# A change to a kernel

A Trainium2 kernel in Tile for eight cores. Each change is traced through the code before it is run; then its result is given, and at the end why.

## The inputs

From the reference program:

~~~python
kernel_name = 'mk_vit_tower_postln_d1_tok_img512_r4_b3beee'
~~~

The reference program's inputs, by name, type and shape, before any split over the cores:

~~~text
x: bfloat16 [128, 64, 64, 3]
L0_tok_conv_w: bfloat16 [16, 16, 15, 128]
L0_tok_conv_b: bfloat16 [128]
L0_tok_gamma: bfloat16 [128]
L0_tok_beta: bfloat16 [128]
L0_tok_dense_w: bfloat16 [128, 128]
L0_tok_dense_b: bfloat16 [128]
L0_attn_w_qkv: bfloat16 [384, 128]
L0_attn_w_o: bfloat16 [128, 128]
L0_ffn_Wr: bfloat16 [128, 4]
L0_ffn_br: bfloat16 [4]
L0_ffn_Wgate: bfloat16 [4, 128, 4]
L0_ffn_bgate: bfloat16 [4, 4]
L0_ffn_W1: bfloat16 [16, 128, 512]
L0_ffn_W3: bfloat16 [16, 128, 512]
L0_ffn_W2: bfloat16 [16, 512, 128]
~~~

## The kernel

This version passes the check below.

~~~python
from concourse import mybir
BF = mybir.dt.bfloat16
F16 = mybir.dt.float16
F32 = mybir.dt.float32
I32 = mybir.dt.int32
ALU = mybir.AluOpType
ACT = mybir.ActivationFunctionType
AX = mybir.AxisListType
def _tap(name, ap):
    pass
def input_shard_spec():
    return {"x": (("core_a", "core_b", "hbm"), None, None, None)}
def _compute(tc, ins, mine, sb, ps, done):
    nc = tc.nc
    V, S, G, T = nc.vector, nc.scalar, nc.gpsimd, nc.tensor
    def sbt(shape, dt, name):
        return sb.tile(shape, dt, name=name)
    x = ins["x"]
    cw4 = ins["L0_tok_conv_w"]
    cwh = cw4[:].rearrange("(h i) j s d -> h (i j) (s d)", h=2)
    X = sbt([128, 8 * 192], BF, "X")
    wt = sbt([128, 5, 2, 384], BF, "wt")
    wh = sbt([128, 2, 128], BF, "wh")
    Xr = sbt([128, 192], BF, "Xr")
    Xh = sbt([128, 4, 2, 64], BF, "Xh")
    warm = sbt([128, 128], BF, "warm")
    ident = sbt([128, 128], F32, "ident")
    tiny = sbt([128, 4], F32, "tiny")
    V.memset(ident[:], 1.0)
    V.memset(warm[:], 0.0)
    V.memset(wt[96:128, 3, 1, :], 0.0)
    V.memset(wt[0:32, 4, 0, :], 0.0)
    V.memset(wt[96:128, 1, :, :], 0.0)
    V.memset(wt[0:1, 2, :, :], 0.0)
    V.memset(wh[:], 0.0)
    V.memset(Xr[:], 0.0)
    V.memset(tiny[:], -0.5)
    nhalf = tiny[:, 0:1]
    V.memset(Xh[:], 0.0)
    V.memset(Xh[0:64, :, 0, 48:49], 1.0)
    def wide(n):
        return warm[:].unsqueeze(1).broadcast_to([128, n, 128])
    xh = x[:].rearrange("b (p h i) w c -> h (b p) (i w c)", p=4, h=2)
    xrow = x[:].rearrange("b i w c -> (b i) (w c)")
    def cslice(rows, cols):
        return cwh[:, rows, cols].rearrange("h p f -> p h f")
    nc.sync.dma_start(out=X[0:64, :], in_=xh[0])
    nc.scalar.dma_start(out=X[64:128, :], in_=xh[1])
    nc.sync.dma_start(out=wt[:, 0, :, :], in_=cslice(slice(0, 128), slice(0, 384)))
    nc.scalar.dma_start(out=wt[0:112, 3, :, :], in_=cslice(slice(16, 128), slice(1152, 1536)))
    nc.sync.dma_start(out=wt[16:128, 4, :, :], in_=cslice(slice(0, 112), slice(1536, 1920)))
    nc.scalar.dma_start(out=wt[0:112, 1, :, :], in_=cslice(slice(1, 113), slice(384, 768)))
    nc.sync.dma_start(out=wt[112:128, 3, 0, :], in_=cwh[1, 0:16, 1152:1536])
    nc.sync.dma_start(out=wt[0:16, 4, 1, :], in_=cwh[0, 112:128, 1536:1920])
    nc.sync.dma_start(out=wt[16:128, 2, :, :], in_=cslice(slice(15, 127), slice(768, 1152)))
    nc.sync.dma_start(out=wt[112:127, 1, :, :], in_=cslice(slice(113, 128), slice(384, 768)))
    nc.sync.dma_start(out=wt[1:16, 2, :, :], in_=cslice(slice(0, 15), slice(768, 1152)))
    qkvb = sbt([128, 3, 128], BF, "qkvb")
    nc.sync.dma_start(out=qkvb[:], in_=ins["L0_attn_w_qkv"][:].rearrange("(s o) i -> o s i", s=3))
    dwb = sbt([128, 128], BF, "dwb")
    nc.sync.dma_start(out=dwb[:], in_=ins["L0_tok_dense_w"][:])
    colb = sbt([128, 4], BF, "colb")
    for i, n in enumerate(("L0_tok_gamma", "L0_tok_beta", "L0_tok_dense_b")):
        nc.sync.dma_start(out=colb[:, i:i + 1], in_=ins[n][:].unsqueeze(1))
    wob = sbt([128, 128], BF, "wob")
    nc.sync.dma_start(out=wob[:], in_=ins["L0_attn_w_o"][:])
    wrb = sbt([128, 20], BF, "wrb")
    nc.sync.dma_start(out=wrb[:, 0:4], in_=ins["L0_ffn_Wr"][:])
    nc.sync.dma_start(out=wrb[:, 4:20].rearrange("d (g e) -> d g e", g=4), in_=ins["L0_ffn_Wgate"][:].rearrange("g d e -> d g e"))
    rbb = sbt([128, 20], BF, "rbb")
    nc.sync.dma_start(out=rbb[:, 0:4], in_=ins["L0_ffn_br"][:].unsqueeze(0).broadcast_to([128, 4]))
    nc.sync.dma_start(out=rbb[:, 4:20], in_=ins["L0_ffn_bgate"][:].rearrange("g e -> (g e)").unsqueeze(0).broadcast_to([128, 16]))
    w1 = sbt([128, 16, 512], BF, "w1")
    w3 = sbt([128, 16, 512], BF, "w3")
    w2 = sbt([128, 16, 512], BF, "w2")
    for q in range(4):
        e = slice(4 * q, 4 * q + 4)
        nc.sync.dma_start(out=w1[:, e, :], in_=ins["L0_ffn_W1"][e].rearrange("e p h -> p e h"))
        nc.sync.dma_start(out=w3[:, e, :], in_=ins["L0_ffn_W3"][e].rearrange("e p h -> p e h"))
        nc.sync.dma_start(out=w2[:, e, :], in_=ins["L0_ffn_W2"][e].rearrange("e (p k) d -> p e (k d)", k=4))
    S.activation(tiny[:, 1:2], tiny[:, 0:1], ACT.Exp)
    pi = sbt([128, 3], I32, "pi")
    G.iota(pi[:, 0:1], pattern=[[0, 1]], base=0, channel_multiplier=1)
    G.affine_select(out=ident[:], in_=ident[:], pattern=[[-1, 128]], compare_op=ALU.is_equal, fill=0.0, base=0, channel_multiplier=1)
    hm = sbt([128, 8, 16], F16, "hm")
    G.memset(hm[:], 1.0)
    G.affine_select(out=hm[:], in_=hm[:], pattern=[[-16, 8], [0, 16]], compare_op=ALU.is_ge, fill=0.0, base=0, channel_multiplier=1)
    G.affine_select(out=hm[:], in_=hm[:], pattern=[[16, 8], [0, 16]], compare_op=ALU.is_ge, fill=0.0, base=15, channel_multiplier=-1)
    nc.gpsimd.dma_start(out=Xr[1:64, :], in_=xrow[15:15 + 16 * 63:16, :])
    nc.gpsimd.dma_start(out=Xr[64:127, :], in_=xrow[16:16 + 16 * 63:16, :])
    for h in range(2):
        nc.gpsimd.dma_start(out=wh[64:112, h, :], in_=cw4[15 * h, :, 9 + 3 * h:12 + 3 * h, :])
    for h in range(2):
        nc.gpsimd.dma_start(out=wh[0:24, h, :], in_=cw4[h * 8:h * 8 + 8, 0, 3:6, :])
        nc.gpsimd.dma_start(out=wh[24:48, h, :], in_=cw4[h * 8:h * 8 + 8, 15, 6:9, :])
    nc.gpsimd.dma_start(out=wh[48:49, 0, :], in_=ins["L0_tok_conv_b"][:].unsqueeze(0))
    avg = sbt([128, 128], F32, "avg")
    G.memset(avg[:], 1.0 / 128)
    vx = sbt([128, 2, 2, 4, 96], F16, "vx")
    G.memset(vx[:], 0.0)
    hm32 = sbt([128, 8, 16], F32, "hm32")
    G.tensor_copy(hm32[:], hm[:])
    dq = sbt([128, 16], F32, "dq")
    def cols(ap):
        return ap.rearrange("p g (b r) -> p g b r", b=2)[:, :, :, 0:16]
    def win(ap, h):
        return ap[:, h // 2, 32 * (h % 2):32 * (h % 2) + 32]
    idb = sbt([128, 128], BF, "idb")
    V.tensor_copy(idb[:], ident[:])
    idh = sbt([128, 128], F16, "idh")
    pm = sbt([128, 4], F32, "pm")
    V.tensor_scalar(out=pi[:, 1:2], in0=pi[:, 0:1], scalar1=3, scalar2=None, op0=ALU.bitwise_and)
    V.tensor_scalar(out=pi[:, 2:3], in0=pi[:, 0:1], scalar1=15, scalar2=None, op0=ALU.bitwise_and)
    pf = sbt([128, 2], F32, "pf")
    V.tensor_copy(pf[:], pi[:, 1:3])
    V.tensor_scalar(out=pm[:, 0:1], in0=pf[:, 0:1], scalar1=0.5, scalar2=None, op0=ALU.is_gt)
    V.tensor_scalar(out=pm[:, 1:2], in0=pf[:, 0:1], scalar1=2.5, scalar2=None, op0=ALU.is_lt)
    V.tensor_scalar(out=pm[:, 2:3], in0=pf[:, 1:2], scalar1=14.5, scalar2=None, op0=ALU.is_lt)
    V.tensor_scalar(out=pm[:, 3:4], in0=pf[:, 1:2], scalar1=0.5, scalar2=None, op0=ALU.is_gt)
    wps = ps.tile([128, 512], F32, name="wps", tag="a")
    for _ in range(7):
        T.matmul(wps[:], warm[:], wide(4), start=True, stop=True)
    X4 = X[:].rearrange("p (i w c) -> p i w c", i=8, w=64)
    Xp = sbt([128, 4, 3, 128], BF, "Xp")
    for c in (0, 1, 2):
        dst = Xp[:, :, c, :].rearrange("p x (i j) -> p i x j", i=8)
        src = X4[:, :, :, c].rearrange("p i (x j) -> p i x j", x=4)
        (S.copy if c == 2 else V.tensor_copy)(dst, src)
    xT = sbt([128, 4, 2, 256], BF, "xT")
    def flip(c, bank, eng):
        xp = ps.tile([128, 4, 2, 64], BF, name="xp", tag=bank)
        for px in range(4):
            src = Xp[:, px, c, :] if c < 3 else Xh[:, px].rearrange("p a k -> p (a k)")
            T.transpose(xp[:, px].rearrange("k h b -> k (h b)"), src, idb[:])
        dst = xT[:, c].rearrange("k h (b x) -> k x h b", x=4)
        (V.tensor_copy if eng is V else S.copy)(dst, xp[:])
    flip(0, "e", V)
    flip(1, "f", S)
    flip(2, "g", V)
    V.tensor_copy(Xh[:, 1:4, 0, 0:24].rearrange("p x (i c) -> p x i c", c=3), X4[:, :, 15:63:16, :].rearrange("p i w c -> p w i c"))
    V.tensor_copy(Xh[:, 0:3, 0, 24:48].rearrange("p x (i c) -> p x i c", c=3), X4[:, :, 16:64:16, :].rearrange("p i w c -> p w i c"))
    for r in range(2):
        pr = slice(64 * r, 64 * r + 64)
        V.tensor_scalar(
            out=Xh[pr, :, 1, 0:48], in0=Xr[pr, :].rearrange("p (x k) -> p x k", x=4),
            scalar1=pm[pr, r:r + 1], scalar2=None, op0=ALU.mult)
    for s in (1, 2):
        V.tensor_scalar(out=wt[:, s], in0=wt[:, s], scalar1=pm[:, s + 1:s + 2], scalar2=None, op0=ALU.mult)
    V.tensor_copy(idh[:], ident[:])
    order = [(s, kt) for s in (0, 3, 4, 1, 2) for kt in range(6)]
    ys_ = [ps.tile([128, 128], F32, name="y", tag="ah"[t]) for t in range(2)]
    def conv():
        for n, (s, kt) in enumerate(order):
            if n % 6 == 0:
                for t in range(2):
                    for (s_, k_) in order[n:n + 6]:
                        T.matmul(ys_[t][:], xT[:, k_ // 2, k_ % 2, t * 128:t * 128 + 128], wt[:, s_, k_ % 2, (k_ // 2) * 128:(k_ // 2) * 128 + 128], start=(n == 0 and k_ == 0), stop=False)
                if n == 6:
                    flip(3, "e", S)
                    setup0()
        for t in range(2):
            for h in range(2):
                T.matmul(ys_[t][:], xT[:, 3, h, t * 128:t * 128 + 128], wh[:, h, :], start=False, stop=(h == 1))
    col = sbt([128, 4], F32, "col")
    dw = sbt([128, 128], F32, "dw")
    voT = sbt([128, 2, 128], F32, "voT")
    wqm = sbt([128, 8, 128], BF, "wqm")
    A = sbt([128, 8, 128], BF, "A")
    wr = sbt([128, 20], F32, "wr")
    rb = sbt([128, 20], F32, "rb")
    wrc = sbt([128, 20], F32, "wrc")
    big = sbt([128, 2, 128], F32, "big")
    hmf = sbt([128, 8], F32, "hmf")
    def setup0():
        V.tensor_copy(hmf[:], hm[:, :, 0])
        V.tensor_reduce(out=dq[:], in_=ident[:].rearrange("p (h q) -> p q h", h=8), axis=AX.X, op=ALU.add)
        for h in range(8):
            if h % 2:
                S.activation(wqm[:, h, :], qkvb[:, 0, :], ACT.Copy, scale=hmf[:, h:h + 1])
            else:
                V.tensor_scalar(out=wqm[:, h, :], in0=qkvb[:, 0, :], scalar1=hmf[:, h:h + 1], scalar2=None, op0=ALU.mult)
        S.copy(dw[:], dwb[:])
        S.copy(col[:, 0:3], colb[:, 0:3])
    def setup1():
        for g in range(2):
            ap_ = ps.tile([128, 4, 128], F32, name="ap_", tag="eg"[g])
            for h in range(4):
                T.matmul(ap_[:, h, :], wqm[:, 4 * g + h, :], qkvb[:, 1, :], start=True, stop=True)
            S.copy(A[:, 4 * g:4 * g + 4, :], ap_[:])
        wtp = ps.tile([128, 2, 128], BF, name="wtp", tag="e")
        T.transpose(wtp[:, 0, :], qkvb[:, 2, :], idb[:])
        T.transpose(wtp[:, 1, :], wob[:], idb[:])
        S.copy(voT[:], wtp[:])
    def wcopy():
        S.copy(wr[:], wrb[:])
        S.copy(rb[:], rbb[:])
    def wcent():
        wmp = ps.tile([128, 20], F32, name="wmp", tag="h")
        T.matmul(wmp[:], avg[:], wr[:], start=True, stop=True)
        V.tensor_tensor(out=wrc[:], in0=wr[:], in1=wmp[:], op=ALU.subtract)
    def preload():
        S.activation(tiny[:, 2:3], tiny[:, 0:1], ACT.Silu)
    def fill(n):
        idle = ps.tile([128, 256], F32, name="idle", tag="h" if "rr" in D[1] else "f")
        for _ in range(n):
            T.matmul(idle[:, 0:256], warm[:], wide(2), start=True, stop=True)
    def rstd(dst, mvt, eps):
        vv = sb.tile([128, 1], F32, name="vv", bufs=4)
        V.tensor_scalar(out=vv[:], in0=mvt[:, 1:2], scalar1=eps, scalar2=None, op0=ALU.add)
        G.tensor_tensor(out=dst, in0=vv[:], in1=nhalf, op=ALU.pow)
    h2h = sbt([128, 2, 128], F16, "h2h")
    h2T = sbt([128, 256], F16, "h2T")
    tw = sbt([128, 2, 16], F32, "tw")
    routed = set()
    begun = []
    banks = [dict(zip(
        ("y", "yp", "hp", "zp0", "zp1", "vp", "sc", "ptp", "rr", "rq", "cx", "lp", "h2p"), k))
        for k in ("acbdcbdcbacdc", "hghhgehgfegeg")]
    D = [{"y": ys_[t]} for t in range(2)]
    def w(t, name, shape, dt=F32):
        D[t][name] = sb.tile([128] + shape, dt, name=name, bufs=2)
        return D[t][name][:]
    def pw(t, name, shape, dt=F32):
        D[t][name] = ps.tile([128] + shape, dt, name=name, tag=banks[t][name])
        return D[t][name][:]
    def stats(t, src, k):
        V.bn_stats(out=w(t, "st" + k, [6]), in_=D[t][src][:])
    def aggr(t, k, eps):
        V.bn_aggr(out=w(t, "mv" + k, [2]), in_=D[t]["st" + k][:])
        rstd(w(t, "rs" + k, [1]), D[t]["mv" + k], eps)
    def norm1(t):
        d = D[t]
        mv, rs = d["mv1"], d["rs1"]
        yn = w(t, "yn", [128])
        if t == 0:
            V.tensor_scalar(out=yn, in0=d["y"][:], scalar1=mv[:, 0:1], scalar2=rs[:], op0=ALU.subtract, op1=ALU.mult)
        else:
            V.scalar_tensor_tensor(out=w(t, "nb", [1]), in0=mv[:, 0:1], scalar=-1.0, in1=rs[:], op0=ALU.mult, op1=ALU.mult)
            S.activation(yn, d["y"][:], ACT.Identity, scale=rs[:], bias=d["nb"][:])
        _tap("yn%d" % t, yn)
    def turn1(t):
        T.transpose(pw(t, "yp", [128]), D[t]["yn"][:], ident[:])
    def affine(t):
        yT, yp = w(t, "yT", [128]), D[t]["yp"][:]
        if t == 0:
            V.tensor_scalar(out=yT, in0=yp, scalar1=col[:, 0:1], scalar2=col[:, 1:2], op0=ALU.mult, op1=ALU.add)
        else:
            S.activation(yT, yp, ACT.Identity, scale=col[:, 0:1], bias=col[:, 1:2])
    def dense(t):
        T.matmul(pw(t, "hp", [128]), dw[:], D[t]["yT"][:], start=True, stop=True)
    def bias16(t):
        hTb, hp = w(t, "hTb", [128], BF), D[t]["hp"][:]
        if t == 0:
            V.tensor_scalar(out=hTb, in0=hp, scalar1=col[:, 2:3], scalar2=None, op0=ALU.add)
        else:
            S.activation(hTb, hp, ACT.Identity, bias=col[:, 2:3], scale=1.0)
    def bias32(t):
        S.activation(w(t, "hT", [128]), D[t]["hp"][:], ACT.Identity, bias=col[:, 2:3], scale=1.0)
        _tap("hT%d" % t, D[t]["hT"][:])
    def zmm(t, g):
        zp = pw(t, "zp%d" % g, [4, 8, 16])
        for h in range(4):
            T.matmul(zp[:, h].rearrange("p i q -> p (i q)"), A[:, 4 * g + h, :], D[t]["hTb"][:], start=True, stop=True)
    def zcopy(t, g):
        Zs = w(t, "Zs", [8, 8, 16], BF) if g == 0 else D[t]["Zs"][:]
        (V.tensor_copy if g else S.copy)(Zs[:, :, 4 * g:4 * g + 4, :].rearrange("p i h q -> p h i q"), D[t]["zp%d" % g][:])
    def scores(t):
        sc = pw(t, "sc", [8, 16])
        for i in range(8):
            T.matmul(sc[:, i, :], D[t]["Zs"][:, i].rearrange("p h q -> p (h q)"), D[t]["hTb"][:, i * 16:(i + 1) * 16], start=True, stop=True)
    def values(t):
        T.matmul(pw(t, "vp", [128]), D[t]["hT"][:], voT[:, 0, :], start=True, stop=True)
    def vsplit(t, k):
        vph = D[t]["vp"][:].rearrange("p (g b v) -> p g b v", g=4, b=2)
        if k == 0:
            S.copy(cols(vx[:, t, 0]), vph)
        else:
            V.tensor_tensor(out=cols(vx[:, t, 1]), in0=vph, in1=cols(vx[:, t, 0]), op=ALU.subtract)
    def rowmax(t):
        V.tensor_reduce(out=w(t, "mx", [8]), in_=D[t]["sc"][:], axis=AX.X, op=ALU.max)
    def submax(t):
        V.tensor_tensor(out=w(t, "sm_", [8, 16]), in0=D[t]["sc"][:], in1=D[t]["mx"][:].unsqueeze(2).broadcast_to([128, 8, 16]), op=ALU.subtract)
    def expo(t):
        S.activation(w(t, "pe", [8, 16], F16), D[t]["sm_"][:], ACT.Exp, scale=0.25)
    def turn2(t):
        T.transpose(pw(t, "ptp", [128], F16), D[t]["pe"][:].rearrange("p i k -> p (i k)"), idh[:])
    def ptcopy(t):
        S.copy(w(t, "pt", [8, 16], F16), D[t]["ptp"][:].rearrange("p (h q) -> p h q", h=8))
    def resid(t, k):
        if k == 0:
            T.matmul(pw(t, "rr", [128]), D[t]["hT"][:], ident[:], start=True, stop=False, skip_group_check=True)
        else:
            T.matmul(pw(t, "rq", [128]), ident[:], D[t]["hT"][:], start=True, stop=False, skip_group_check=True)
    def zsum(t):
        V.tensor_reduce(out=w(t, "z", [8]), in_=D[t]["pe"][:], axis=AX.X, op=ALU.add)
    def zinv(t):
        V.reciprocal(w(t, "rz", [8]), D[t]["z"][:])
        G.tensor_tensor(
            out=w(t, "Dz", [8, 16]), in0=D[t]["rz"][:].unsqueeze(2).broadcast_to([128, 8, 16]),
            in1=dq[:].unsqueeze(1).broadcast_to([128, 8, 16]), op=ALU.mult)
    def spread(t, g):
        PT = w(t, "PT", [8, 8, 16], F16) if g == 0 else D[t]["PT"][:]
        V.tensor_tensor(
            out=PT[:, 4 * g:4 * g + 4], in0=D[t]["pt"][:, 4 * g:4 * g + 4, :].unsqueeze(2).broadcast_to([128, 4, 8, 16]),
            in1=hm[:].unsqueeze(1).broadcast_to([128, 4, 8, 16]), op=ALU.mult)
    def mix(t, g):
        cx = pw(t, "cx", [2, 128]) if g == 0 else D[t]["cx"][:]
        for h in range(4 * g, 4 * g + 4):
            r = slice(32 * (h // 2), 32 * (h // 2) + 32)
            for k in range(2):
                T.matmul(cx[r, 0, :], win(vx[:, t, k], h), D[t]["PT"][:, h].rearrange("p i q -> p (i q)"), start=(h % 2 + k == 0), stop=(h % 2 + k == 2), skip_group_check=True, tile_position=(0, r.start))
    def zmat(t):
        T.matmul(D[t]["cx"][:, 1, :], hm32[:].rearrange("p h q -> p (h q)"), D[t]["Dz"][:].rearrange("p i q -> p (i q)"), start=True, stop=True, skip_group_check=True)
    def zcol(t):
        S.copy(w(t, "rzT", [128]), D[t]["cx"][:, 1, :])
    def ctx(t):
        V.tensor_tensor(out=w(t, "ct", [128]), in0=D[t]["cx"][:, 0, :], in1=D[t]["rzT"][:], op=ALU.mult)
    def outp(t, k):
        if k == 0:
            T.matmul(D[t]["rr"][:], D[t]["ct"][:], voT[:, 1, :], start=False, stop=True, skip_group_check=True)
        else:
            T.matmul(D[t]["rq"][:], voT[:, 1, :], D[t]["ct"][:], start=False, stop=True, skip_group_check=True)
    def rcopy(t):
        S.copy(w(t, "rT", [128]), D[t]["rq"][:])
    def logit(t):
        T.matmul(pw(t, "lp", [20]), D[t]["rT"][:], wrc[:], start=True, stop=True)
    def norm2(t):
        V.tensor_scalar(out=h2h[:, t, :], in0=D[t]["rr"][:], scalar1=D[t]["mv2"][:, 0:1], scalar2=D[t]["rs2"][:], op0=ALU.subtract, op1=ALU.mult)
    def turn3(t):
        T.transpose(pw(t, "h2p", [128], F16), h2h[:, t, :], idh[:])
        S.copy(h2T[:, t * 128:t * 128 + 128], D[t]["h2p"][:])
    def route(t):
        def n(name, shape=(5, 4)):
            return sb.tile([128] + list(shape), F32, name=name, bufs=2)
        def b4(ap):
            return ap.unsqueeze(2).broadcast_to([128, 5, 4])
        lg = n("lg")
        V.scalar_tensor_tensor(
            out=lg[:].rearrange("p g k -> p (g k)"), in0=D[t]["lp"][:], scalar=D[t]["rs2"][:], in1=rb[:], op0=ALU.mult, op1=ALU.add)
        _tap("lg%d" % t, lg[:].rearrange("p g k -> p (g k)"))
        yield
        m1 = n("m1", (5,))
        V.tensor_reduce(out=m1[:], in_=lg[:], axis=AX.X, op=ALU.max)
        yield
        Ls = n("Ls")
        V.tensor_tensor(out=Ls[:], in0=lg[:], in1=b4(m1[:]), op=ALU.subtract)
        th = n("th")
        S.activation(th[:], Ls[:], ACT.Tanh, scale=0.5)
        yield
        i1 = n("i1")
        V.tensor_scalar(out=i1[:], in0=Ls[:], scalar1=0.0, scalar2=None, op0=ALU.is_ge)
        yield
        dn = n("dn")
        V.tensor_scalar(out=dn[:], in0=th[:], scalar1=-1.0, scalar2=1.0, op0=ALU.mult, op1=ALU.add)
        yield
        rdn = n("rdn")
        V.reciprocal(rdn[:], dn[:])
        yield
        ee = n("ee")
        V.scalar_tensor_tensor(out=ee[:], in0=th[:], scalar=1.0, in1=rdn[:], op0=ALU.add, op1=ALU.mult)
        yield
        e2 = n("e2")
        V.scalar_tensor_tensor(out=e2[:], in0=i1[:], scalar=-2.0, in1=ee[:], op0=ALU.mult, op1=ALU.add)
        sm = n("sm", (5,))
        V.tensor_reduce(out=sm[:], in_=ee[:], axis=AX.X, op=ALU.add)
        yield
        m2 = n("m2", (5,))
        V.tensor_reduce(out=m2[:], in_=e2[:], axis=AX.X, op=ALU.max)
        u = n("u", (5,))
        V.tensor_scalar(out=u[:], in0=sm[:], scalar1=0.9, scalar2=-1.0, op0=ALU.mult, op1=ALU.add)
        q1 = n("q1", (5,))
        V.tensor_scalar(out=q1[:], in0=sm[:], scalar1=1e-9, scalar2=1.0, op0=ALU.mult, op1=ALU.add)
        yield
        ac = n("ac", (5,))
        V.tensor_tensor(out=ac[:], in0=u[:], in1=m2[:], op=ALU.is_ge)
        i2 = n("i2")
        V.tensor_tensor(out=i2[:], in0=e2[:], in1=b4(m2[:]), op=ALU.is_equal)
        yield
        m2a = n("m2a", (5,))
        V.tensor_tensor(out=m2a[:], in0=ac[:], in1=m2[:], op=ALU.mult)
        yield
        den = n("den", (5,))
        V.tensor_tensor(out=den[:], in0=m2a[:], in1=q1[:], op=ALU.add)
        a2 = n("a2")
        V.tensor_tensor(out=a2[:], in0=i2[:], in1=b4(m2a[:]), op=ALU.mult)
        yield
        rd = n("rd", (5,))
        V.reciprocal(rd[:], den[:])
        a12 = n("a12")
        V.tensor_tensor(out=a12[:], in0=a2[:], in1=i1[:], op=ALU.add)
        yield
        aw = n("aw")
        V.tensor_tensor(out=aw[:], in0=a12[:], in1=b4(rd[:]), op=ALU.mult)
        yield
        V.scalar_tensor_tensor(
            out=tw[:, t, :].rearrange("p (g k) -> p g k", k=4), in0=aw[:, 1:5, :], scalar=0.5,
            in1=aw[:, 0, :].unsqueeze(2).broadcast_to([128, 4, 4]), op0=ALU.mult, op1=ALU.mult)
        routed.add(t)
        _tap("tw%d" % t, tw[:, t, :])
    def paced(gen, gap):
        for _ in gen:
            yield gap
    def ffn(base):
        h1, h3, sg, gg, yp, yo = {}, {}, {}, {}, {}, {}
        late, ready = [], []
        def up1(n):
            t, e = divmod(n, 16)
            h1[n] = ps.tile([128, 4, 128], F32, name="h1", tag="ab"[n % 2])
            for k in range(4):
                T.matmul(h1[n][:, k, :], w1[:, e, k::4], h2T[:, t * 128:t * 128 + 128], start=True, stop=True)
        def silu(n):
            sg[n] = sb.tile([128, 4, 128], BF, name="sg", bufs=4)
            S.activation(sg[n][:], h1[n][:], ACT.Silu)
        def up3(n):
            t, e = divmod(n, 16)
            h3[n] = ps.tile([128, 4, 128], F32, name="h3", tag="cd"[n % 2])
            for k in range(4):
                T.matmul(h3[n][:, k, :], w3[:, e, k::4], h2T[:, t * 128:t * 128 + 128], start=True, stop=True)
        def gate(n):
            gg[n] = sb.tile([128, 4, 128], BF, name="gg", bufs=4)
            V.tensor_tensor(out=gg[n][:], in0=h3[n][:], in1=sg[n][:], op=ALU.mult)
        def down(n):
            e = n % 16
            yp[n] = ps.tile([128, 128], F32, name="yp2", tag="ef"[n % 2])
            for k in range(4):
                T.matmul(yp[n][:], gg[n][:, k, :], w2[:, e, k * 128:(k + 1) * 128], start=(k == 0), stop=(k == 3))
        def scale(n):
            t, e = divmod(n, 16)
            if e > 12:
                return
            yo[n] = sb.tile([128, 128], F16, name="yo", bufs=8)
            if t in routed:
                S.activation(yo[n][:], yp[n][:], ACT.Copy, scale=tw[:, t, e:e + 1])
            else:
                S.copy(yo[n][:], yp[n][:])
                late.append(n)
        def add(n):
            ready.append(n)
            while ready and ready[0] // 16 in routed:
                k = ready.pop(0)
                t, e = divmod(k, 16)
                if e > 12:
                    V.scalar_tensor_tensor(out=big[:, t, :], in0=yp[k][:], scalar=tw[:, t, e:e + 1], in1=big[:, t, :], op0=ALU.mult, op1=ALU.add)
                    if e == 15:
                        start(last(t), 0.25)
                    continue
                if k in late:
                    G.tensor_tensor(out=yo[k][:], in0=yo[k][:], in1=tw[:, t, e:e + 1].to_broadcast([128, 128]), op=ALU.mult)
                G.tensor_tensor(out=big[:, t, :], in0=h2h[:, t, :] if e == 0 else big[:, t, :], in1=yo[k][:], op=ALU.add)
        for n in range(32):
            for delay, step in ((0.0, up1), (0.45, silu), (0.85, up3), (1.3, gate), (2.45, down), (2.9, scale), (3.3, add)):
                at(base + 0.8 * n + delay, step, n)
    def last(t):
        st = sb.tile([128, 6], F32, name="st3", bufs=2)
        mv3 = sb.tile([128, 2], F32, name="mv3", bufs=2)
        rs3 = sb.tile([128, 1], F32, name="rs3", bufs=2)
        V.bn_stats(out=st[:], in_=big[:, t, :])
        yield 0.3
        V.bn_aggr(out=mv3[:], in_=st[:])
        yield 0.2
        rstd(rs3[:], mv3, 1e-5)
        yield 1.0
        V.tensor_scalar(out=mine[t][:], in0=big[:, t, :], scalar1=mv3[:, 0:1], scalar2=rs3[:], op0=ALU.subtract, op1=ALU.mult)
        done(t)
        yield 0.1
    queue = []
    def start(gen, delay):
        queue.append([now[0] + delay, len(queue), gen])
    def at(time, fn, *args):
        def once():
            fn(*args)
            yield 0.0
        queue.append([time, len(queue), once()])
    now = [0.0]
    def run(*steps):
        for fn, *args in steps:
            fn(*args)
    conv()
    run((stats, 0, "y", "1"), (setup1,), (aggr, 0, "1", 1e-3), (stats, 1, "y", "1"), (aggr, 1, "1", 1e-3), (fill, 3),
        (norm1, 0), (norm1, 1), (turn1, 0), (affine, 0), (fill, 1), (turn1, 1), (affine, 1), (wcopy,),
        (dense, 0), (bias16, 0), (dense, 1), (bias16, 1),
        (zmm, 0, 0), (zmm, 0, 1), (zcopy, 0, 0), (zcopy, 0, 1), (bias32, 0), (bias32, 1), (zmm, 1, 0), (zmm, 1, 1), (zcopy, 1, 0), (zcopy, 1, 1),
        (scores, 0), (rowmax, 0), (values, 0), (vsplit, 0, 0), (submax, 0), (expo, 0), (vsplit, 0, 1),
        (scores, 1), (rowmax, 1), (values, 1), (turn2, 0), (ptcopy, 0), (submax, 1), (expo, 1), (vsplit, 1, 0),
        (zsum, 0), (zinv, 0), (resid, 0, 0), (spread, 0, 0), (turn2, 1), (ptcopy, 1), (spread, 0, 1), (vsplit, 1, 1),
        (resid, 0, 1), (resid, 1, 0), (resid, 1, 1), (zsum, 1), (zinv, 1), (spread, 1, 0),
        (mix, 0, 0), (mix, 0, 1), (zmat, 0), (zcol, 0), (spread, 1, 1), (ctx, 0), (mix, 1, 0), (mix, 1, 1), (zmat, 1), (zcol, 1),
        (outp, 0, 0), (stats, 0, "rr", "2"), (outp, 0, 1), (rcopy, 0), (ctx, 1), (outp, 1, 0), (outp, 1, 1), (aggr, 0, "2", 1e-5), (wcent,),
        (stats, 1, "rr", "2"), (aggr, 1, "2", 1e-5), (rcopy, 1), (preload,), (fill, 4), (logit, 0), (fill, 1),
        (norm2, 0), (logit, 1), (turn3, 0))
    ffn(0.1)
    start(paced(route(0), 0.2), 0.0)
    start(paced(route(1), 0.2), 0.1)
    at(0.5, norm2, 1)
    at(2.0, turn3, 1)
    while queue:
        item = min(queue, key=lambda q: (q[0], q[1]))
        now[0] = item[0]
        try:
            item[0] += next(item[2])
        except StopIteration:
            queue.remove(item)
def kernel(tc, ins, outs):
    nc = tc.nc
    o = outs[0][:].rearrange("(r t b) k f -> t (b k) r f", r=8, t=2)
    with tc.sbuf_pool(name="sbuf", bufs=1) as sb, tc.psum_pool(name="psum", bufs=1) as ps:
        mine = [sb.tile([128, 128], BF, name="mine%d" % t) for t in range(2)]
        every = [sb.tile([128, 8, 128], BF, name="every%d" % t) for t in range(2)]
        def done(t):
            with tc.collective(replica_groups=[list(range(8))], shared_outs=[every[t][:]], sems=1) as cc:
                (recv,) = cc.sems
                cc.remote_dma_broadcast_einops(every[t][:], mine[t][:], remote_sem=recv, repeat="R p f -> S p R f")
                cc.wait_inc(recv, 16, acquire=[every[t][:]])
            nc.sync.dma_start(out=o[t], in_=every[t][:])
        with tc.manual_schedule(engines={mybir.EngineType.PE, mybir.EngineType.Activation, mybir.EngineType.DVE}):
            _compute(tc, ins, mine, sb, ps, done)
~~~

## The check

Each version is built for the chip and then run in the instruction-level simulator with its race detector on. The run must end, and the outputs must be finite and agree with the reference within bounds. A version can fail by a data race, a semaphore race, a deadlock, NaN or inf, wrong values, a read of memory that it has not written, or a refusal by the build. The simulator fills memory that was never written with NaN and refuses most reads of bytes that still belong to an earlier tile. Tile gives a tile its slot at its first write; tiles of one tag take their slots in the order in which the code first writes them, while other ready work may be reordered; a deadlock over slots is found when the kernel is built.

## Change 1, to the kernel above

~~~diff
--- before.py
+++ after.py
@@ -490,7 +490,7 @@
         (norm2, 0), (logit, 1), (turn3, 0))
     ffn(0.1)
     start(paced(route(0), 0.2), 0.0)
-    start(paced(route(1), 0.2), 0.1)
+    start(paced(route(1), 0.8), 4.0)
     at(0.5, norm2, 1)
     at(2.0, turn3, 1)
     while queue:
~~~

### Trace

1. The diff has one hunk. `start(paced(route(1), 0.2), 0.1)` becomes `start(paced(route(1), 0.8), 4.0)`. No shape, operand or tile definition changes. What moves is the place in the emitted code of every instruction of `route(1)`: its read of `D[1]["lp"]` (PSUM), its reads of `rs2` and `rb`, its SBUF temporaries with `bufs=2`, the write of `tw[:, 1, :]`, and `routed.add(1)`.

2. Emission times of `route(1)`. The generator yields 14 times: after lg, m1, th, i1, dn, rdn, ee, sm, q1, i2, m2a, a2, a12 and aw. The `tw` write came at 0.1 + 14·0.2 = 2.9 and now comes at 4.0 + 14·0.8 = 15.2. The first instruction, which reads `D[t]["lp"][:]`, came at 0.1 and now comes at 4.0.

3. Is `tw[:, 1, :]` still written before its readers? Token tile 1 begins at n=16. `scale(16)` runs at 0.1 + 12.8 + 2.9 = 15.8 and `add(16)` at 16.2. Both follow 15.2, so `if t in routed` is true for n=16 through 31 and the read follows the write. The `late` path is not taken for t=1, and this place is sound. For t=0, `route(0)` still ends at 2.8, and `scale(0)` is at 3.0, unchanged.

4. SBUF temporaries: `n(...)` makes each name once per route, two in all, with `bufs=2`. Each route keeps its own slot, so stretching route 1 blocks nobody. `D[1]["rs2"]` is likewise one of two slots of its name, written by `aggr` before the queue starts.

5. PSUM is next: which tag holds `lp` for t=1? In `"hghhgehgfegeg"` the twelfth letter belongs to `lp`: y h, yp g, hp h, zp0 h, zp1 g, vp e, sc h, ptp g, rr f, rq e, cx g, lp **e**, h2p g. The pool has `bufs=1`, so tag e has one slot. `logit(1)` writes `lp` in the `run` list, ahead of the queue.

6. Who takes tag e next? `down` allocates `ps.tile(..., name="yp2", tag="ef"[n % 2])`, so `down(0)` takes e. Its time is 0.1 + 0.0 + 2.45 = 2.55. Before the change the only reader of `lp`(1), the `lg` instruction, stood at 0.1, ahead of `down(0)`. Now it stands at 4.0, behind it. The first matmul of `down(0)` needs the slot, and the slot is free only when every accessor of `lp`(1) has finished, the `lg` read included.

7. A late reader alone would only delay the PE, if VectorE could reach it. Can it? `tc.manual_schedule` names PE, Activation and DVE, so each of these keeps its emitted order. VectorE's emitted work before 4.0 includes `gate(0)` at 1.4, `gate(1)` at 2.2, `gate(2)` at 3.0 and `gate(3)` at 3.8. `gate(3)` reads `h3[3]`, written by `up3(3)` on the PE at 0.1 + 2.4 + 0.85 = 3.35. The Trainium skill's PSUM page states that the VectorE queue is strict FIFO, and that matmuls start and complete in program order.

8. Follow the cycle. PE: `down(0)` (2.55) stands before `up3(3)` (3.35) and waits for the release of `lp`(1). That release waits for `lg` of route 1 on VectorE (4.0). VectorE reaches `lg` only after `gate(3)` (3.8). `gate(3)` waits for `up3(3)`, which is behind `down(0)` on the PE. No instruction in the loop can go first. `up3(2)` is nominally also 2.55, a near tie with `down(0)`, but the loop through n=3 does not depend on how it falls.

9. Does any freedom break the loop? The PE and DVE orders are both fixed by the manual schedule, GpSimd is not in the loop, and the tag has no second slot. Reordering of "other ready work" is therefore no way out.

10. Other tags: `rr`(1) in f is read by `norm2(1)` at 0.5, before `down(1)` at 3.35. `h2p`(1) in g is copied within `turn3(1)` at 2.0. `lp`(0) in d is read at 0.0, before `up3(1)` at 1.75. These remain clean.

11. Weighing: the arithmetic and ordering on `tw` would still hold, but the slot of tag e is asked for by `down(0)` before its last reader is emitted, and that reader sits behind work which needs the PE to pass `down(0)`. The cycle exists on every schedule and would be met while slots are assigned at build, before any value is computed. The forecast is a deadlock.

Verdict before the run: it deadlocks (chance of passing: 4 in 100).

### Result

The version deadlocked.

~~~text
concourse.bass_interp.DeadlockException: Deadlock detected!
Tile yp2_673 (needed by I-674, InstMatmult from kernel.py::426) is waiting for a slot of tag 'e' of pool 'psum' (bufs=1); all of that tag's slots are held by lp_584.
If the tiles on a line above must be live at the same time, raise bufs= for their tag or give some of them another tag.
Core 0, ins I-675, InstMatmult from kernel.py::426 deadlocked waiting for instruction I-674, InstMatmult from kernel.py::426 to start in instruction I-675
Core 0, ins I-676, InstMatmult from kernel.py::426 deadlocked waiting for instruction I-675, InstMatmult from kernel.py::426 to start in instruction I-676
Core 0, ins I-679, InstMatmult from kernel.py::418 deadlocked waiting for instruction I-677, InstMatmult from kernel.py::426 to start in instruction I-679
Core 0, ins I-680, InstMatmult from kernel.py::418 deadlocked waiting for instruction I-679, InstMatmult from kernel.py::418 to start in instruction I-680
Core 0, ins I-681, InstMatmult from kernel.py::418 deadlocked waiting for instruction I-679, InstMatmult from kernel.py::418 to start in instruction I-681
Core 0, ins I-682, InstMatmult from kernel.py::418 deadlocked waiting for instruction I-681, InstMatmult from kernels/tile_own_a
~~~

## Trying a fix

Steps 5 to 8 found this fault: `lp_584` is `lp` of token tile 1 in tag e, and `yp2_673` of `down(0)` waits at I-674. A repair must supply `lp`(1) a bank that no FFN tile takes: h, last used earlier by `fill`.

~~~diff
--- before.py
+++ after.py
@@ -216,5 +216,5 @@
     banks = [dict(zip(
         ("y", "yp", "hp", "zp0", "zp1", "vp", "sc", "ptp", "rr", "rq", "cx", "lp", "h2p"), k))
-        for k in ("acbdcbdcbacdc", "hghhgehgfegeg")]
+        for k in ("acbdcbdcbacdc", "hghhgehgfeghg")]
     D = [{"y": ys_[t]} for t in range(2)]
     def w(t, name, shape, dt=F32):
~~~

The FFN takes tags a to f only, so nothing waits for `lp`(1) in h. The last earlier h tile is `idle` of `fill(1)`, whose matmuls precede `logit(1)` on the PE; `wmp` and `sc`(1) are read before that. The tag count stays eight, one bank each. Route temporaries keep two slots, and `tw[:, 1, :]` at 15.2 still precedes `scale(16)` at 15.8. A second fault hidden behind the first is the small remaining risk. Chance of passing: 94 in 100.

The patched version passed the check.

The run confirms that `lp`(1) in h passes with route 1 still paced at 0.8 from 4.0; it was not run on a chip. The patch cures the fault: one letter moves, and no part of the change is given up, only h stays held until the `lg` read. A new bank is not the only repair, though the try says "must": an SBUF copy of `lp`(1) ahead of `ffn` would free tag e too, untested. Tag g would not do: `turn3(1)` takes it at 2.0.

## Why change 1 failed

The rule comes from the code and the message: with one slot per tag, the next tile's writer waits for the last reader of the one before, so under a fixed order on PE and DVE that reader may not stand behind work that needs the waiting writer. The passing kernel had the same banks, but its start delay of 0.1 put the `lg` read ahead of 2.55.

On a chip. The build stops while the instructions are being ordered, so no program exists and nothing reaches a chip.

The trace in hindsight. Steps 5 to 8 decided it and hold; the recount gives the same values, 14 yields included. The tie left open in step 8 fell with `down(0)` first: counted from the diff's line 490, line 418 is the matmul of `up3`, and I-679 waits directly behind I-677. Had `up3(2)` gone ahead, `up1(4)` at 3.3 would stand there instead. So `gate(2)` at 3.0 already closes a loop. The order of step 3, `tw` for t=1 at 15.2 ahead of `scale(16)` at 15.8, follows from the code. The pass of the patched version agrees with it but does not prove it, because `late` and `ready` also serve a token tile that is not yet routed. No second fault showed.

To carry over. When a step is emitted later under a fixed engine order, check each tile that it is last to use, in PSUM or SBUF: if the tile that must take over its slot is first written earlier in the order, and work ahead of that last use needs the writing engine to get past that write, the build deadlocks.
